# A change to a kernel

A Trainium2 kernel in raw Bass. Each change is traced through the code before it is run; then its result is given, and at the end why.

## The inputs

From the reference program:

~~~python
kernel_name = 'mk_adaln_d1_jaxref_r8_b23a58'
~~~

The reference program's inputs, by name, type and shape:

~~~text
L0_attn_x: float32 [2, 2048, 128]
L0_attn_Wi: float32 [384, 128]
L0_attn_conv_w: float32 [192, 1, 4]
L0_attn_conv_b: float32 [192]
L0_attn_Wg: float32 [384, 192]
L0_attn_bg: float32 [384]
L0_attn_forget_base: float32 [192]
L0_attn_Wo: float32 [128, 192]
L0_ffn_centroids: float32 [8, 128]
L0_ffn_ln_g: float32 [8, 128]
L0_ffn_ln_b: float32 [8, 128]
L0_ffn_w1: float32 [8, 128, 512]
L0_ffn_b1: float32 [8, 512]
L0_ffn_w2: float32 [8, 512, 128]
L0_ffn_b2: float32 [8, 128]
L0_c: float32 [2, 128]
L0_wmod: float32 [128, 768]
~~~

## The kernel

This version passes the check below. Parts that the changes do not touch are left out, as marked.

~~~python
from contextlib import ExitStack
import concourse.bass as bass
from concourse import mybir
ALU = mybir.AluOpType
ACT = mybir.ActivationFunctionType
AX = mybir.AxisListType
F32 = mybir.dt.float32
BF16 = mybir.dt.bfloat16
I32 = mybir.dt.int32
U32 = mybir.dt.uint32
P = 128
EPS = 1e-5
CONV_B, BG_F, BG_I, FORGET, CONV_W, LN_G, LN_B, COND, CENT, SMALL = 0, 3, 6, 9, 12, 24, 32, 40, 42, 50
def ge(eng, sem, value):
    if isinstance(value, int) and value <= 0:
        return
    eng.wait_ge(sem, value)
def ge_apart(eng, sem, value, passed):
    ge(eng, sem, value)
    if not isinstance(value, int):
        eng.sem_inc(passed, 1)
def adaln_block_kernel(nc, x_d, WiT_d, WgT_d, WoT_d, small_d, w1_d, b1_d, w2_d, b2_d, wmod_d, out_d):
    B, T, D = x_d.shape
    HID = WgT_d.shape[0]
    E, _, F = w1_d.shape
    TC = 512
    NC = T // TC
    NJ = TC // P
    NI = B * NJ
    NT = B * T // P
    HH = HID - P
    FJ = F // P
    G = 3
    NP = NT + E - 1
    RING = 4
    PAY = 2 * D + 4
    NM = 4 * G
    assert B == 2 and HH == 64 and D == P and T % TC == 0 and (NP - 3) % RING == 0
    ctx = ExitStack()
    with ctx:
        def sb(name, shape, dt=F32):
            return ctx.enter_context(nc.sbuf_tensor(name, shape, dt))
        def ps(name):
            return ctx.enter_context(nc.psum_tensor(name, [P, 512], F32))
        def sem(name):
            return ctx.enter_context(nc.semaphore(name))
        rows_d = nc.dram_tensor("rows_d", [B * T, PAY], F32, kind="Internal").ap()
        WiT = sb("WiT", [P, 2 * HID])
        WgA = sb("WgA", [P, 2 * HID])
        WgH = sb("WgH", [P, 2 * HID])
        WgD = sb("WgD", [P, 2, P])
# ... lines 52 to 55 left out
        small = sb("small", [P, SMALL])
# ... lines 57 to 80 left out
        bgh = sb("bgh", [P, 2 * G])
        xs = sb("xs", [P, NC, NI, D])
        up = sb("up", [P, G, 3 + T])
        uc = sb("uc", [P, G, TC])
        gg = sb("gg", [P, G, T])
        n1 = sb("n1", [P, NI, D])
        hT = sb("hT", [P, B, TC])
# ... lines 88 to 91 left out
        tf = sb("tf", [P, G, TC])
        ti = sb("ti", [P, G, TC])
        av = sb("av", [P, G, TC])
        bt = sb("bt", [P, G, TC])
        vx = sb("vx", [P, G, TC])
# ... lines 97 to 100 left out
        h2T = sb("h2T", [P, NI, P])
# ... lines 102 to 105 left out
        O = sb("O", [P, B, NC * NJ, E], BF16)
# ... lines 107 to 125 left out
        eoi = sb("eoi", [P, NP], I32)
# ... lines 127 to 135 left out
        hs = h2T[:, 0:FJ, :].rearrange("p j f -> p (j f)")
        hTs = h2T[:, FJ:2 * FJ, :].rearrange("p j f -> p (j f)")
        psT = [ps("psT0"), ps("psT1")]
        psM = [ps(f"psM{i}") for i in range(4)]
        psO = [ps("psO0"), ps("psO1")]
        psH, psHT, psY = psM[0], psM[1], [psM[2], psM[3]]
        s_small, s_wmod, s_wi, s_wg, s_wo = sem("small_in"), sem("wmod_in"), sem("wi_in"), sem("wg_in"), sem("wo_in")
        s_x = [sem(f"x{c}_in") for c in range(NC)]
        s_ew, s_out = sem("experts_in"), sem("out_written")
        s_id0, s_const, s_zero, s_iota = sem("ident_zeroed"), sem("ident"), sem("zeroed"), sem("iotas")
        s_cond, s_silu, s_siluB, s_mod, s_modev = sem("cond_tanh"), sem("silu"), sem("siluB"), sem("mod_mm"), sem("mod_copied")
        s_prep, s_dexp, s_decay, s_wog, s_wgd = sem("prep"), sem("decay_exp"), sem("decay"), sem("wo_gated"), sem("wg_diag")
# ... lines 148 to 151 left out
        s_n1, s_xt, s_hT = sem("n1"), sem("x_turned"), sem("hT")
        s_mm, s_ev = sem("proj_mm"), sem("proj_read")
        s_conv, s_a, s_sq, s_y, s_beta = sem("conv"), sem("alpha"), sem("alpha_sq"), sem("one_less_sq"), sem("beta")
        s_v, s_xin, s_scan, s_carry, s_g = sem("gated_beta"), sem("rec_in"), sem("scan"), sem("carry"), sem("gelu_h")
        s_op, s_x1, s_n2, s_h2m, s_h2 = sem("wo_mm"), sem("x1"), sem("n2"), sem("h2_scaled"), sem("h2")
        s_rm, s_r, s_xn = sem("gb_h2"), sem("resid"), sem("xn")
        s_h2p, s_h2T, s_aff, s_am, s_ar = sem("h2_turned"), sem("h2T"), sem("aff_mm"), sem("aff_max"), sem("aff_read")
        s_rt, s_O, s_row = sem("route_steps"), sem("onehot"), sem("rows_written")
        s_cnt, s_tab, s_tabA, s_idx, s_tabs = sem("counts_mm"), sem("table_steps"), sem("slot_onehots"), sem("index_mm"), sem("tables")
        s_passed = [sem(f"{e}_passed") for e in ("dve", "pool", "sp")]
# ... lines 162 to 167 left out
        s_ta, s_gs, s_t2, s_o = sem("page_tanh"), sem("page_gate"), sem("page_yg"), sem("page_out")
        def tm(s):
            return bass.ds(s * TC, TC)
        def bc(ap, n):
            return ap.unsqueeze(1).to_broadcast([P, n, ap.shape[-1]])
        block = ctx.enter_context(nc.Block())
        @block.sync
        def _(sp):
# ... lines 176 to 193 left out
            def store_rows(c):
                ge_apart(sp, s_xn, NI * c + NI, s_passed[2])
                ge_apart(sp, s_r, 2 * c + 2, s_passed[2])
                ge_apart(sp, s_rt, 3 * c + 1, s_passed[2])
                for b in range(B):
                    sp.dma_start(rows_d[bass.ds(b * T + c * TC, TC), :].rearrange("(j p) d -> p j d", p=P),
                                 pay[:, b * NJ:(b + 1) * NJ, :]).then_inc(s_row, 16)
            store_rows(0)
            with sp.Fori(1, NC - 1) as c:
                store_rows(c)
            sp.wait_ge(s_conv, 12 * NC)
            sp.dma_start(w2.rearrange("p (n d) -> p n d", d=D),
                         w2_d.rearrange("e (j p) d -> p (e j) d", p=P)).then_inc(s_ew, 16)
            sp.wait_ge(s_g, NC)
            sp.dma_start(b1B, b1_d.partition_broadcast(P)).then_inc(s_ew, 16)
            store_rows(NC - 1)
            sp.wait_ge(s_row, 16 * B * NC)
        @block.tensor
        def _(pe):
# ... lines 213 to 219 left out
                pe.matmul(psM[b][:, :], siluB[:, b, :], wmod[:, 2 * D:6 * D], start=True, stop=True).then_inc(s_mod, 1)
            def turn_x(c):
                for b in range(B):
                    ge(pe, s_n1, NI * c + NJ * (b + 1))
                    if isinstance(c, int) and c == 0:
                        pe.wait_ge(s_modev, 4)
                    for j in range(NJ):
                        mm = pe.transpose(psT[b][:, j * P:(j + 1) * P], n1[:, b * NJ + j, :], ident[:, :])
                    mm.then_inc(s_xt, 1)
            def project(c, k, parts):
                ge(pe, s_ev, NM * c + k - 3)
                for out, lhsT, rhs, start, stop in parts:
                    mm = pe.matmul(out, lhsT, rhs, start=start, stop=stop, skip_group_check=True)
                mm.then_inc(s_mm, 1)
            def project_in(c):
                ge(pe, s_hT, 2 * c + 2)
                for k in range(6):
                    ch = HID * (1 - k // 3)
                    ring = psM[k % 4]
                    g = k % 3
                    if g < 2:
                        project(c, k, [(ring[:, :], WiT[:, ch:ch + P], hT[:, g, :], True, True)])
                    else:
                        project(c, k, [(ring[b * HH:(b + 1) * HH, :], WiT[:, ch + P:ch + HID], hT[:, b, :], True, True)
                                       for b in range(B)])
            def project_gates(c):
                ge(pe, s_conv, 12 * c + 12)
                for k in range(6, 12):
                    o = HID * ((k - 6) // 3)
                    ring = psM[k % 4]
                    g = k % 3
                    if g < 2:
                        half = slice(g * HH, (g + 1) * HH)
                        project(c, k, [(ring[:, :], WgA[:, o:o + P], uc[:, g, :], True, False),
                                       (ring[:, :], WgH[half, o:o + P], uc[half, 2, :], False, True)])
                    else:
                        project(c, k, [(ring[:, :], WgD[:, (k - 6) // 3, :], uc[:, 2, :], True, False)]
                                + [(ring[b * HH:(b + 1) * HH, :], WgA[:, o + P:o + HID], uc[:, b, :], False, True)
                                   for b in range(B)])
            def project_out(c):
                ge(pe, s_g, c + 1)
                ge(pe, s_ar, c)
                for b in range(B):
                    half = slice(b * HH, (b + 1) * HH)
                    for j in range(NJ):
                        out = psO[b][:, j * D:(j + 1) * D]
                        pe.matmul(out, gh[:, b, j * P:(j + 1) * P], WoAg[:, b, :], start=True, stop=False)
                        mm = pe.matmul(out, gh[half, 2, j * P:(j + 1) * P], WoHg[half, :], start=False, stop=True)
                    mm.then_inc(s_op, 1)
            def affinities(c):
                for b in range(B):
                    ge(pe, s_h2, 2 * c + b + 1)
                    for j in range(NJ):
                        mm = pe.transpose(psT[b][:, j * P:(j + 1) * P], h2[:, b * NJ + j, :], ident[:, :])
                    mm.then_inc(s_h2p, 1)
                ge(pe, s_x1, 2 * c + 2)
                for b in range(B):
                    ge(pe, s_h2T, 2 * c + b + 1)
                    for j in range(NJ):
                        i = b * NJ + j
                        mm = pe.matmul(psO[0][:, i * E:(i + 1) * E], h2T[:, i, :], small[:, CENT:CENT + E],
                                       start=True, stop=True)
                mm.then_inc(s_aff, 1)
            pe.wait_ge(s_const, 1)
# ... lines 284 to 286 left out
            pe.wait_ge(s_wg, 48)
            pe.wait_ge(s_wgd, 4)
            project_gates(0)
            pe.wait_ge(s_wog, 3)
            with pe.Fori(1, NC) as c:
                turn_x(c)
                project_in(c)
                project_out(c - 1)
                project_gates(c)
                affinities(c - 1)
            project_out(NC - 1)
            affinities(NC - 1)
            onehots = O[:, :, :, :].rearrange("p b t e -> p (b t e)")
            pe.wait_ge(s_O, 2 * NC)
            pe.matmul(psM[0][:, 0:NT * E], below[:, :], onehots, start=True, stop=True).then_inc(s_cnt, 1)
# ... lines 302 to 305 left out
                mm = pe.matmul(psM[2][:, 0:2 * NP], slotA[:, t, :], pageR[:, t, :, :].rearrange("p a n -> p (a n)"),
                               start=(t == 0), stop=(t == NT - 1))
            mm.then_inc(s_idx, 1)
            def expert(k):
                return pe.value_load(eoi[0:1, bass.ds(k, 1)], min_val=0, max_val=E - 1)
            def turn_page(k, q, lap):
                pe.wait_ge(s_gat[q], 16 * (lap + 1))
                ge(pe, s_pxT, k)
                pe.transpose(psT[0][:, 0:P], pg[:, q, 0:D], ident[:, :]).then_inc(s_pt, 1)
            def up_page(k, e):
                pe.wait_ge(s_pxT, k + 1)
                ge(pe, s_ph, k)
                pe.matmul(psH[:, :], xT, w1[:, bass.ds(e * F, F)], start=True, stop=True).then_inc(s_p1, 1)
# ... lines 319 to 324 left out
            def down_page(k, q, lap, e):
                pe.wait_ge(s_phT, k + 1)
                ge(pe, s_t1[q % 2], 2 * lap + q // 2)
                for j in range(FJ):
                    mm = pe.matmul(psY[q % 2][:, 0:D], hTs[:, j * P:(j + 1) * P], w2[:, bass.ds(e * F + j * D, D)],
                                   start=(j == 0), stop=(j == FJ - 1))
                mm.then_inc(s_p2, 1)
            pe.wait_ge(s_tabs, 3)
            pe.wait_ge(s_ew, 64)
            turn_page(0, 0, 0)
            up_page(0, expert(0))
            turn_page(1, 1, 0)
            def page(k, q, lap, last=NP):
                turn_h(k)
                if not isinstance(k, int) or k + 1 < NP:
                    up_page(k + 1, expert(k + 1))
                if not isinstance(k, int) or k + 2 < NP:
                    turn_page(k + 2, (q + 2) % RING, lap + (q + 2) // RING)
                down_page(k, q, lap, expert(k))
            for k in range(RING):
                page(k, k, 0)
            with pe.Fori(1, NP // RING) as lap:
                for q in range(RING):
                    page(lap * RING + q, q, lap)
            for k in range(NP // RING * RING, NP):
                page(k, k % RING, k // RING)
        @block.scalar
        def _(act):
            act.wait_ge(s_small, 16)
# ... lines 354 to 356 left out
            def scale_hT(c):
                for b in range(B):
                    ge(act, s_xt, 2 * c + b + 1)
                    ge(act, s_mm, NM * (c - 1) + 6)
                    act.activation(hT[:, b, :], psT[b][:, :], ACT.Identity, bias=modT[:, b:b + 1],
                                   scale=modT[:, 2 + b:3 + b]).then_inc(s_hT, 1)
            def read_in(c):
                for g in range(G):
                    ge(act, s_mm, NM * c + g + 1)
                    act.activation(up[:, g, bass.ds(c * TC + 3, TC)], psM[g][:, :], ACT.Copy).then_inc(s_ev, 1)
                for g in range(G):
                    ge(act, s_mm, NM * c + 3 + g + 1)
                    act.activation(gg[:, g, tm(c)], psM[(3 + g) % 4][:, :], ACT.Gelu).then_inc(s_ev, 1)
            def read_gates(c):
                for k in range(6, 12):
                    g = k % 3
                    ge(act, s_mm, NM * c + k + 1)
                    if k == 9:
                        ge(act, s_v, c)
                    act.activation((tf if k < 9 else ti)[:, g, :], psM[k % 4][:, :], ACT.Tanh,
                                   bias=bgh[:, k - 6:k - 5], scale=0.5).then_inc(s_ev, 1)
            def alpha_beta(c):
                ge(act, s_scan, 3 * c)
                for g in range(G):
                    ge(act, s_ev, NM * c + 7 + g)
                    act.activation(av[:, g, :], tf[:, g, :], ACT.Exp, bias=decay[:, 4, g:g + 1],
                                   scale=decay[:, 4, g:g + 1]).then_inc(s_a, 1)
                ge(act, s_a, 3 * c + 3)
                act.activation(tf[:, :, :], av[:, :, :], ACT.Square).then_inc(s_sq, 1)
                ge(act, s_y, c + 1)
                act.activation(bt[:, :, :], bt[:, :, :], ACT.Sqrt, bias=epsc[:, :]).then_inc(s_beta, 1)
            def copy_h2T(c):
                for b in range(B):
                    ge(act, s_h2p, 2 * c + b + 1)
                    ge(act, s_aff, c)
                    act.activation(h2T[:, b * NJ:(b + 1) * NJ, :].rearrange("p j t -> p (j t)"), psT[b][:, :],
                                   ACT.Copy).then_inc(s_h2T, 1)
            act.wait_ge(s_modev, 2)
            scale_hT(0)
            act.wait_ge(s_zero, 1)
            read_in(0)
            act.wait_ge(s_prep, 5)
            read_gates(0)
            act.wait_ge(s_decay, 8)
            act.wait_ge(s_iota, 1)
            alpha_beta(0)
            with act.Fori(1, NC) as c:
                scale_hT(c)
                read_in(c)
                read_gates(c)
                copy_h2T(c - 1)
                alpha_beta(c)
            copy_h2T(NC - 1)
            def expert(k):
                return act.value_load(eoi[0:1, bass.ds(k, 1)], min_val=0, max_val=E - 1)
            def scale_page(k):
                e = expert(k)
                act.wait_ge(s_pt, k + 1)
                ge(act, s_p1, k)
                act.activation(xT, psT[0][:, 0:P], ACT.Identity, bias=small[:, bass.ds(LN_B + e, 1)],
                               scale=small[:, bass.ds(LN_G + e, 1)]).then_inc(s_pxT, 1)
            def page(k, q, lap):
                act.wait_ge(s_pht, k + 1)
                ge(act, s_p2, k)
                act.activation(hTs, psHT[:, :], ACT.Relu).then_inc(s_phT, 1)
                if not isinstance(k, int) or k + 2 < NP:
                    scale_page(k + 2)
                act.wait_ge(s_gat[q], 16 * (lap + 1))
                ge(act, s_al[q % 2], 2 * lap + q // 2)
                act.activation(ta[:, q % 2:q % 2 + 1], pg[:, q, 2 * D:2 * D + 1], ACT.Tanh, scale=0.5).then_inc(s_ta, 1)
            act.wait_ge(s_tabs, 3)
            scale_page(0)
            scale_page(1)
            for k in range(RING):
                page(k, k, 0)
            with act.Fori(1, NP // RING) as lap:
                for q in range(RING):
                    page(lap * RING + q, q, lap)
            for k in range(NP // RING * RING, NP):
                page(k, k % RING, k // RING)
        @block.vector
        def _(dve):
            v = dve
# ... lines 440 to 463 left out
            def ln_stats(n, c, tile):
                for i in range(NI):
                    v.bn_stats(st[:, n, i, :], tile(i)).then_inc(s_st[n], 1)
                ge_apart(v, s_st[n], NI * c + NI, s_passed[0])
                for i in range(NI):
                    v.bn_aggr(mv[:, n, i, :], st[:, n, i, :]).then_inc(s_mv[n], 1)
            def ln_out(n, c, tile, out, done):
                ge(v, s_rs[n], c + 1)
                for i in range(NI):
                    v.tensor_scalar(out(i), tile(i), mv[:, n, i, 0:1], rs[:, n, i:i + 1], ALU.subtract,
                                    ALU.mult).then_inc(done, 1)
            def ln1(c):
                ln_stats(0, c, lambda i: xs[:, c, i, :])
                ge(v, s_xt, 2 * c)
                ln_out(0, c, lambda i: xs[:, c, i, :], lambda i: n1[:, i, :], s_n1)
            def conv(c):
                ge(v, s_ev, NM * c + 3)
                for g in range(G):
                    v.tensor_scalar(uc[:, g, :], up[:, g, bass.ds(c * TC + 3, TC)],
                                    small[:, CONV_W + 9 + g:CONV_W + 10 + g], small[:, CONV_B + g:CONV_B + g + 1],
                                    ALU.mult, ALU.add).then_inc(s_conv, 1)
                for n in range(1, 4):
                    for g in range(G):
                        ge(v, s_conv, 12 * c + 3 * n + g - 2)
                        w = CONV_W + 3 * (3 - n) + g
                        v.scalar_tensor_tensor(out=uc[:, g, :], in0=up[:, g, bass.ds(c * TC + 3 - n, TC)],
                                               scalar=small[:, w:w + 1], in1=uc[:, g, :], op0=ALU.mult,
                                               op1=ALU.add).then_inc(s_conv, 1)
            def residual(c):
                for b in range(B):
                    ge(v, s_op, 2 * c + b + 1)
                    xb = xs[:, c, b * NJ:(b + 1) * NJ, :].rearrange("p j d -> p (j d)")
                    v.tensor_tensor(xb, xb, psO[b][:, :], ALU.add).then_inc(s_x1, 1)
                ge_apart(v, s_x1, 2 * c + 2, s_passed[0])
                ln_stats(1, c, lambda i: xs[:, c, i, :])
                ge(v, s_h2p, 2 * c)
                ge(v, s_rm, 2 * c)
                ln_out(1, c, lambda i: xs[:, c, i, :], lambda i: h2[:, i, :], s_n2)
                for b in range(B):
                    ge(v, s_h2m, 2 * c + b + 1)
                    hb = h2[:, b * NJ:(b + 1) * NJ, :]
                    v.tensor_tensor(hb, hb, bc(sbB[:, b, :], NJ), ALU.add).then_inc(s_h2, 1)
                ge(v, s_h2, 2 * c + 2)
                ln_stats(2, c, lambda i: h2[:, i, :])
                ge(v, s_row, 16 * B * c)
                ln_out(2, c, lambda i: h2[:, i, :], lambda i: pay[:, i, 0:D], s_xn)
                for b in range(B):
                    ge(v, s_rm, 2 * c + b + 1)
                    rb = pay[:, b * NJ:(b + 1) * NJ, D:2 * D]
                    v.tensor_tensor(rb, rb, xs[:, c, b * NJ:(b + 1) * NJ, :], ALU.add).then_inc(s_r, 1)
            def recur(c):
                ge(v, s_beta, c + 1)
                v.scalar_tensor_tensor(out=vx[:, :, :], in0=ti[:, :, :], scalar=1.0, in1=bt[:, :, :],
                                       op0=ALU.add, op1=ALU.mult).then_inc(s_v, 1)
                ge(v, s_xin, c + 1)
                ge(v, s_g, c)
                for g in range(G):
                    if isinstance(c, int) and c == 0:
                        first = 0.0
                    else:
                        first = hc[:, g:g + 1]
                        if g == 0:
                            ge(v, s_carry, c)
                    v.tensor_tensor_scan(hh[:, g, :], av[:, g, :], vx[:, g, :], first, ALU.mult,
                                         ALU.add).then_inc(s_scan, 1)
                ge(v, s_scan, 3 * c + 3)
                v.tensor_copy(hc[:, :], hh[:, :, TC - 1]).then_inc(s_carry, 1)
            def route(c):
                ge(v, s_aff, c + 1)
                aff = psO[0][:, 0:NI * E].rearrange("p (i e) -> p i e", e=E)
                v.tensor_reduce(am[:, :], aff, AX.X, ALU.max).then_inc(s_am, 1)
                ge(v, s_am, c + 1)
                v.tensor_copy(pay[:, :, 2 * D], am[:, :]).then_inc(s_rt, 1)
                v.tensor_tensor(oh[:, 0, :, :], aff, am[:, :].unsqueeze(2).to_broadcast([P, NI, E]),
                                ALU.is_equal).then_inc(s_ar, 1)
                ge(v, s_ar, c + 1)
                v.tensor_tensor(oh[:, 1, :, :], oh[:, 0, :, :], bc(iotaE[:, :], NI), ALU.mult).then_inc(s_rt, 1)
                ge(v, s_rt, 3 * c + 2)
                v.tensor_reduce(em[:, :], oh[:, 1, :, :], AX.X, ALU.min).then_inc(s_rt, 1)
                ge(v, s_rt, 3 * c + 3)
                for b in range(B):
                    v.tensor_tensor(O[:, b, bass.ds(c * NJ, NJ), :], bc(iotaE[:, :], NJ),
                                    em[:, b * NJ:(b + 1) * NJ].unsqueeze(2).to_broadcast([P, NJ, E]),
                                    ALU.is_equal).then_inc(s_O, 1)
            v.wait_ge(s_x[0], 32)
            ln1(0)
            v.wait_ge(s_wg, 48)
            v.wait_ge(s_zero, 1)
            for n in range(2):
# ... lines 553 to 592 left out
            prep(v.tensor_tensor(acc, acc, s, ALU.mult))
            v.scalar_tensor_tensor(out=acc, in0=acc, scalar=-8.0, in1=decay[:, 3, :], op0=ALU.mult,
                                   op1=ALU.add).then_inc(s_decay, 1)
            recur(0)
            for c in range(1, NC):
                v.wait_ge(s_x[c], 32)
            with v.Fori(1, NC) as c:
                ln1(c)
                conv(c)
                residual(c - 1)
                recur(c)
                route(c - 1)
            residual(NC - 1)
            route(NC - 1)
            tb = [0]
            def tab(ins):
                ins.then_inc(s_tab, 1)
                tb[0] += 1
                v.wait_ge(s_tab, tb[0])
# ... lines 612 to 660 left out
            tab(v.tensor_tensor(val[:, 3, :], val[:, 3, :], val[:, 2, :], ALU.add))
            tab(v.tensor_scalar(isb1[:, :], val[:, 2, :], float(T), None, ALU.is_ge))
            v.tensor_copy(sidx[:, :], val[:, 3, :]).then_inc(s_tabs, 1)
            def expert(k):
                return v.value_load(eoi[0:1, bass.ds(k, 1)], min_val=0, max_val=E - 1)
            def bias_h(k):
                e = expert(k)
                v.wait_ge(s_p1, k + 1)
                ge(v, s_pht, k)
                v.tensor_tensor(hs, psH[:, :], b1B[:, bass.ds(e * F, F)], ALU.add).then_inc(s_ph, 1)
            def page(k, q, lap):
                if not isinstance(k, int) or k + 1 < NP:
                    bias_h(k + 1)
                two = q % 2
                v.tensor_scalar(gs[:, two, :], gbdiff[:, :], isb1[:, bass.ds(k, 1)], None, ALU.mult).then_inc(s_gs, 1)
                v.wait_ge(s_ta, k + 1)
                v.tensor_scalar(al[:, two:two + 1], ta[:, two:two + 1], 1.0, 0.5, ALU.add, ALU.mult).then_inc(s_al[two], 1)
                v.wait_ge(s_gs, 2 * k + 1)
                v.tensor_tensor(gs[:, two, :], gs[:, two, :], gbB[:, 0, :], ALU.add).then_inc(s_gs, 1)
                e = expert(k)
                v.wait_ge(s_p2, k + 1)
                v.tensor_tensor(t1[:, two, :], psY[two][:, 0:D], b2B[:, bass.ds(e * D, D)], ALU.add).then_inc(s_t1[two], 1)
                v.wait_ge(s_t1[two], 2 * lap + q // 2 + 1)
# ... lines 684 to 690 left out
                v.tensor_tensor(og[:, q, :], t1[:, two, :], pg[:, q, D:2 * D], ALU.add).then_inc(s_o, 1)
            v.wait_ge(s_tabs, 3)
            v.wait_ge(s_ew, 64)
            bias_h(0)
            for k in range(RING):
                page(k, k, 0)
            with v.Fori(1, NP // RING) as lap:
                for q in range(RING):
                    page(lap * RING + q, q, lap)
            for k in range(NP // RING * RING, NP):
                page(k, k % RING, k // RING)
        @block.gpsimd
        def _(pool):
            g = pool
# ... lines 705 to 715 left out
            def rstd(n, c):
                ge_apart(g, s_mv[n], NI * c + NI, s_passed[1])
                g.tensor_scalar(ve[:, n, :], mv[:, n, :, 1], EPS, None, ALU.add).then_inc(s_ve[n], 1)
                ge(g, s_ve[n], c + 1)
                g.tensor_tensor(rs[:, n, :], ve[:, n, :], mhalf[:, :], ALU.pow).then_inc(s_rs[n], 1)
            def modulate(c):
                rstd(1, c)
                for b in range(B):
                    ge(g, s_n2, NI * c + NJ * (b + 1))
                    hb = h2[:, b * NJ:(b + 1) * NJ, :]
                    g.tensor_tensor(hb, hb, bc(cbB[:, b, :], NJ), ALU.mult).then_inc(s_h2m, 1)
                ge(g, s_row, 16 * B * c)
                rstd(2, c)
                for b in range(B):
                    ge(g, s_h2, 2 * c + b + 1)
                    g.tensor_tensor(pay[:, b * NJ:(b + 1) * NJ, D:2 * D], h2[:, b * NJ:(b + 1) * NJ, :],
                                    bc(gbB[:, b, :], NJ), ALU.mult).then_inc(s_rm, 1)
            def recur(c):
                ge(g, s_sq, c + 1)
                ge_apart(g, s_v, c, s_passed[1])
                g.tensor_scalar(bt[:, :, :], tf[:, :, :], -1.0, 1.0, ALU.mult, ALU.add).then_inc(s_y, 1)
                ge(g, s_v, c + 1)
                g.tensor_tensor(vx[:, :, :], vx[:, :, :], uc[:, :, :], ALU.mult).then_inc(s_xin, 1)
                ge(g, s_scan, 3 * c + 3)
                ge(g, s_op, 2 * c)
                g.tensor_tensor(gh[:, :, :], gg[:, :, tm(c)], hh[:, :, :], ALU.mult).then_inc(s_g, 1)
# ... lines 742 to 748 left out
            g.iota(iotaT[:, :], pattern=[[1, NT]], base=0, channel_multiplier=0, allow_small_or_imprecise_dtypes=True)
            g.iota(part1[:, :], pattern=[[0, 1]], base=1, channel_multiplier=1, allow_small_or_imprecise_dtypes=True)
            g.memset(onesf[:, :], 1.0).then_inc(s_iota, 1)
            recur(0)
            with g.Fori(1, NC) as c:
                rstd(0, c)
                modulate(c - 1)
                recur(c)
            modulate(NC - 1)
            def gather(k, q):
                g.tensor_copy(gix[:, q:q + 1], gidx[:, bass.ds(k, 1)]).then_inc(s_gix, 1)
                ge_apart(g, s_gix, k + 1, s_passed[1])
# ... lines 761 to 783 left out
def kernel(**inputs):
# ... lines 785 to 790 left out
    H = a["L0_attn_Wg"].shape[1]
    bg = a["L0_attn_bg"]
    cw = a["L0_attn_conv_w"][:, 0, :]
    small = _np.concatenate(
        [groups(a["L0_attn_conv_b"]), groups(bg[:H]), groups(bg[H:]), groups(a["L0_attn_forget_base"])]
        + [groups(cw[:, k]) for k in range(cw.shape[1])]
        + [a["L0_ffn_ln_g"].T, a["L0_ffn_ln_b"].T, a["L0_c"].T, a["L0_ffn_centroids"].T], axis=1)
# ... lines 798 to 804 left out
    args = [nc.dram_tensor(n, v.shape, mybir.dt.from_np(v.dtype), kind="ExternalInput").ap() for n, v in arrays.items()]
    shape = a["L0_attn_x"].shape
    out = nc.dram_tensor("out", (shape[0] * shape[1], shape[2]), F32, kind="ExternalOutput").ap()
# ... lines 808 to 811 left out
~~~

## The check

Each version is built for the chip and then run in the instruction-level simulator with its race detector on. The run must end, and the outputs must be finite and agree with the reference within bounds. A version can fail by a data race, a semaphore race, a deadlock, NaN or inf, wrong values, a read of memory that it has not written, or a refusal by the build. The simulator fills memory that was never written with NaN and refuses most reads of bytes that still belong to an earlier tile. The race detector takes semaphore waits and drains, with what follows from them, as order. Queue order serves between TensorE's matmuls and transposes, except in the row-tile case below; on another engine it does not order a compute instruction's write after an earlier compute instruction's read, whatever the distance. It also counts as data races, when nothing orders them, two engines on one PSUM bank and 32-partition quadrant, reads included; two matmuls from different row tiles of one tiling mode into one bank and quadrant; and two Pool instructions in which different Q7 cores both read or both write the same 16 partitions, the cores being counted from each operand's start partition. A wait on an engine's compute instruction covers its earlier compute instructions. Most reads of SBUF or PSUM bytes last written under another tensor's name are refused, padding included.

## Change 1, to the kernel above

~~~diff
--- before.py
+++ after.py
@@ -136,9 +136,10 @@
         hs = h2T[:, 0:FJ, :].rearrange("p j f -> p (j f)")
         hTs = h2T[:, FJ:2 * FJ, :].rearrange("p j f -> p (j f)")
         psT = [ps("psT0"), ps("psT1")]
-        psM = [ps(f"psM{i}") for i in range(4)]
+        psM = [ps(f"psM{g}") for g in range(G)]
+        psA = ps("psA")
         psO = [ps("psO0"), ps("psO1")]
-        psH, psHT, psY = psM[0], psM[1], [psM[2], psM[3]]
+        psH, psHT, psY = psM[0], psM[1], [psO[0], psO[1]]
         s_small, s_wmod, s_wi, s_wg, s_wo = sem("small_in"), sem("wmod_in"), sem("wi_in"), sem("wg_in"), sem("wo_in")
         s_x = [sem(f"x{c}_in") for c in range(NC)]
         s_ew, s_out = sem("experts_in"), sem("out_written")
@@ -168,6 +169,9 @@
         s_ta, s_gs, s_t2, s_o = sem("page_tanh"), sem("page_gate"), sem("page_yg"), sem("page_out")
         def tm(s):
             return bass.ds(s * TC, TC)
+        def experts(eng, k, n):
+            return nc.values_load_multi_w_load_instructions(eoi[0:1, bass.ds(k, n)], engines=[eng.engine], min_val=0,
+                                                            max_val=E - 1)[1]
         def bc(ap, n):
             return ap.unsqueeze(1).to_broadcast([P, n, ap.shape[-1]])
         block = ctx.enter_context(nc.Block())
@@ -198,15 +202,15 @@
                 for b in range(B):
                     sp.dma_start(rows_d[bass.ds(b * T + c * TC, TC), :].rearrange("(j p) d -> p j d", p=P),
                                  pay[:, b * NJ:(b + 1) * NJ, :]).then_inc(s_row, 16)
-            store_rows(0)
-            with sp.Fori(1, NC - 1) as c:
+            for c in range(NC - 2):
                 store_rows(c)
             sp.wait_ge(s_conv, 12 * NC)
             sp.dma_start(w2.rearrange("p (n d) -> p n d", d=D),
                          w2_d.rearrange("e (j p) d -> p (e j) d", p=P)).then_inc(s_ew, 16)
             sp.wait_ge(s_g, NC)
             sp.dma_start(b1B, b1_d.partition_broadcast(P)).then_inc(s_ew, 16)
-            store_rows(NC - 1)
+            for c in range(NC - 2, NC):
+                store_rows(c)
             sp.wait_ge(s_row, 16 * B * NC)
         @block.tensor
         def _(pe):
@@ -220,6 +224,7 @@
                 pe.matmul(psM[b][:, :], siluB[:, b, :], wmod[:, 2 * D:6 * D], start=True, stop=True).then_inc(s_mod, 1)
             def turn_x(c):
                 for b in range(B):
+                    ge(pe, s_h2T, 2 * (c - 3) + b + 1)
                     ge(pe, s_n1, NI * c + NJ * (b + 1))
                     if isinstance(c, int) and c == 0:
                         pe.wait_ge(s_modev, 4)
@@ -227,7 +232,7 @@
                         mm = pe.transpose(psT[b][:, j * P:(j + 1) * P], n1[:, b * NJ + j, :], ident[:, :])
                     mm.then_inc(s_xt, 1)
             def project(c, k, parts):
-                ge(pe, s_ev, NM * c + k - 3)
+                ge(pe, s_ev, NM * c + k - G + 1)
                 for out, lhsT, rhs, start, stop in parts:
                     mm = pe.matmul(out, lhsT, rhs, start=start, stop=stop, skip_group_check=True)
                 mm.then_inc(s_mm, 1)
@@ -235,7 +240,7 @@
                 ge(pe, s_hT, 2 * c + 2)
                 for k in range(6):
                     ch = HID * (1 - k // 3)
-                    ring = psM[k % 4]
+                    ring = psM[k % G]
                     g = k % 3
                     if g < 2:
                         project(c, k, [(ring[:, :], WiT[:, ch:ch + P], hT[:, g, :], True, True)])
@@ -246,7 +251,7 @@
                 ge(pe, s_conv, 12 * c + 12)
                 for k in range(6, 12):
                     o = HID * ((k - 6) // 3)
-                    ring = psM[k % 4]
+                    ring = psM[k % G]
                     g = k % 3
                     if g < 2:
                         half = slice(g * HH, (g + 1) * HH)
@@ -258,7 +263,7 @@
                                    for b in range(B)])
             def project_out(c):
                 ge(pe, s_g, c + 1)
-                ge(pe, s_ar, c)
+                ge(pe, s_x1, 2 * c)
                 for b in range(B):
                     half = slice(b * HH, (b + 1) * HH)
                     for j in range(NJ):
@@ -266,18 +271,20 @@
                         pe.matmul(out, gh[:, b, j * P:(j + 1) * P], WoAg[:, b, :], start=True, stop=False)
                         mm = pe.matmul(out, gh[half, 2, j * P:(j + 1) * P], WoHg[half, :], start=False, stop=True)
                     mm.then_inc(s_op, 1)
-            def affinities(c):
+            def turn_h2(c):
                 for b in range(B):
                     ge(pe, s_h2, 2 * c + b + 1)
+                    ge(pe, s_hT, 2 * min(c + 2, NC - 1) + b + 1)
                     for j in range(NJ):
                         mm = pe.transpose(psT[b][:, j * P:(j + 1) * P], h2[:, b * NJ + j, :], ident[:, :])
                     mm.then_inc(s_h2p, 1)
-                ge(pe, s_x1, 2 * c + 2)
+            def affinities(c):
+                ge(pe, s_ar, c)
                 for b in range(B):
                     ge(pe, s_h2T, 2 * c + b + 1)
                     for j in range(NJ):
                         i = b * NJ + j
-                        mm = pe.matmul(psO[0][:, i * E:(i + 1) * E], h2T[:, i, :], small[:, CENT:CENT + E],
+                        mm = pe.matmul(psA[:, i * E:(i + 1) * E], h2T[:, i, :], small[:, CENT:CENT + E],
                                        start=True, stop=True)
                 mm.then_inc(s_aff, 1)
             pe.wait_ge(s_const, 1)
@@ -287,15 +294,21 @@
             pe.wait_ge(s_wg, 48)
             pe.wait_ge(s_wgd, 4)
             project_gates(0)
-            pe.wait_ge(s_wog, 3)
-            with pe.Fori(1, NC) as c:
-                turn_x(c)
-                project_in(c)
-                project_out(c - 1)
-                project_gates(c)
-                affinities(c - 1)
-            project_out(NC - 1)
-            affinities(NC - 1)
+            for s in range(NC + 2):
+                if s < NC:
+                    if s:
+                        project_gates(s)
+                if s >= 2:
+                    turn_h2(s - 2)
+                if s + 1 < NC:
+                    turn_x(s + 1)
+                    project_in(s + 1)
+                if s >= 2:
+                    affinities(s - 2)
+                if 1 <= s <= NC:
+                    if s == 1:
+                        pe.wait_ge(s_wog, 3)
+                    project_out(s - 1)
             onehots = O[:, :, :, :].rearrange("p b t e -> p (b t e)")
             pe.wait_ge(s_O, 2 * NC)
             pe.matmul(psM[0][:, 0:NT * E], below[:, :], onehots, start=True, stop=True).then_inc(s_cnt, 1)
@@ -306,8 +319,6 @@
                 mm = pe.matmul(psM[2][:, 0:2 * NP], slotA[:, t, :], pageR[:, t, :, :].rearrange("p a n -> p (a n)"),
                                start=(t == 0), stop=(t == NT - 1))
             mm.then_inc(s_idx, 1)
-            def expert(k):
-                return pe.value_load(eoi[0:1, bass.ds(k, 1)], min_val=0, max_val=E - 1)
             def turn_page(k, q, lap):
                 pe.wait_ge(s_gat[q], 16 * (lap + 1))
                 ge(pe, s_pxT, k)
@@ -332,22 +343,25 @@
             pe.wait_ge(s_tabs, 3)
             pe.wait_ge(s_ew, 64)
             turn_page(0, 0, 0)
-            up_page(0, expert(0))
+            es = experts(pe, 0, RING + 1)
+            up_page(0, es[0])
             turn_page(1, 1, 0)
-            def page(k, q, lap, last=NP):
+            def page(k, q, lap, es):
                 turn_h(k)
                 if not isinstance(k, int) or k + 1 < NP:
-                    up_page(k + 1, expert(k + 1))
+                    up_page(k + 1, es[q + 1])
                 if not isinstance(k, int) or k + 2 < NP:
                     turn_page(k + 2, (q + 2) % RING, lap + (q + 2) // RING)
-                down_page(k, q, lap, expert(k))
+                down_page(k, q, lap, es[q])
             for k in range(RING):
-                page(k, k, 0)
+                page(k, k, 0, es)
             with pe.Fori(1, NP // RING) as lap:
+                es = experts(pe, lap * RING, RING + 1)
                 for q in range(RING):
-                    page(lap * RING + q, q, lap)
+                    page(lap * RING + q, q, lap, es)
+            es = experts(pe, NP // RING * RING, NP % RING)
             for k in range(NP // RING * RING, NP):
-                page(k, k % RING, k // RING)
+                page(k, k % RING, k // RING, es)
         @block.scalar
         def _(act):
             act.wait_ge(s_small, 16)
@@ -366,16 +380,16 @@
                     act.activation(up[:, g, bass.ds(c * TC + 3, TC)], psM[g][:, :], ACT.Copy).then_inc(s_ev, 1)
                 for g in range(G):
                     ge(act, s_mm, NM * c + 3 + g + 1)
-                    act.activation(gg[:, g, tm(c)], psM[(3 + g) % 4][:, :], ACT.Gelu).then_inc(s_ev, 1)
+                    act.activation(gg[:, g, tm(c)], psM[g][:, :], ACT.Gelu).then_inc(s_ev, 1)
             def read_gates(c):
                 for k in range(6, 12):
                     g = k % 3
                     ge(act, s_mm, NM * c + k + 1)
                     if k == 9:
                         ge(act, s_v, c)
-                    act.activation((tf if k < 9 else ti)[:, g, :], psM[k % 4][:, :], ACT.Tanh,
+                    act.activation((tf if k < 9 else ti)[:, g, :], psM[k % G][:, :], ACT.Tanh,
                                    bias=bgh[:, k - 6:k - 5], scale=0.5).then_inc(s_ev, 1)
-            def alpha_beta(c):
+            def alpha(c):
                 ge(act, s_scan, 3 * c)
                 for g in range(G):
                     ge(act, s_ev, NM * c + 7 + g)
@@ -383,6 +397,7 @@
                                    scale=decay[:, 4, g:g + 1]).then_inc(s_a, 1)
                 ge(act, s_a, 3 * c + 3)
                 act.activation(tf[:, :, :], av[:, :, :], ACT.Square).then_inc(s_sq, 1)
+            def beta(c):
                 ge(act, s_y, c + 1)
                 act.activation(bt[:, :, :], bt[:, :, :], ACT.Sqrt, bias=epsc[:, :]).then_inc(s_beta, 1)
             def copy_h2T(c):
@@ -396,44 +411,48 @@
             act.wait_ge(s_zero, 1)
             read_in(0)
             act.wait_ge(s_prep, 5)
-            read_gates(0)
-            act.wait_ge(s_decay, 8)
-            act.wait_ge(s_iota, 1)
-            alpha_beta(0)
-            with act.Fori(1, NC) as c:
-                scale_hT(c)
-                read_in(c)
-                read_gates(c)
-                copy_h2T(c - 1)
-                alpha_beta(c)
-            copy_h2T(NC - 1)
-            def expert(k):
-                return act.value_load(eoi[0:1, bass.ds(k, 1)], min_val=0, max_val=E - 1)
-            def scale_page(k):
-                e = expert(k)
+            for s in range(NC + 2):
+                if s < NC:
+                    read_gates(s)
+                if s >= 2:
+                    copy_h2T(s - 2)
+                if s + 1 < NC:
+                    scale_hT(s + 1)
+                if s < NC:
+                    if s == 0:
+                        act.wait_ge(s_decay, 8)
+                        act.wait_ge(s_iota, 1)
+                    alpha(s)
+                    beta(s)
+                if s + 1 < NC:
+                    read_in(s + 1)
+            def scale_page(k, e):
                 act.wait_ge(s_pt, k + 1)
                 ge(act, s_p1, k)
                 act.activation(xT, psT[0][:, 0:P], ACT.Identity, bias=small[:, bass.ds(LN_B + e, 1)],
                                scale=small[:, bass.ds(LN_G + e, 1)]).then_inc(s_pxT, 1)
-            def page(k, q, lap):
+            def page(k, q, lap, es):
                 act.wait_ge(s_pht, k + 1)
                 ge(act, s_p2, k)
                 act.activation(hTs, psHT[:, :], ACT.Relu).then_inc(s_phT, 1)
                 if not isinstance(k, int) or k + 2 < NP:
-                    scale_page(k + 2)
+                    scale_page(k + 2, es[q + 2])
                 act.wait_ge(s_gat[q], 16 * (lap + 1))
                 ge(act, s_al[q % 2], 2 * lap + q // 2)
                 act.activation(ta[:, q % 2:q % 2 + 1], pg[:, q, 2 * D:2 * D + 1], ACT.Tanh, scale=0.5).then_inc(s_ta, 1)
             act.wait_ge(s_tabs, 3)
-            scale_page(0)
-            scale_page(1)
+            es = experts(act, 0, RING + 2)
+            scale_page(0, es[0])
+            scale_page(1, es[1])
             for k in range(RING):
-                page(k, k, 0)
+                page(k, k, 0, es)
             with act.Fori(1, NP // RING) as lap:
+                es = experts(act, lap * RING, RING + 2)
                 for q in range(RING):
-                    page(lap * RING + q, q, lap)
+                    page(lap * RING + q, q, lap, es)
+            es = experts(act, NP // RING * RING, NP % RING)
             for k in range(NP // RING * RING, NP):
-                page(k, k % RING, k // RING)
+                page(k, k % RING, k // RING, es)
         @block.vector
         def _(dve):
             v = dve
@@ -472,10 +491,6 @@
                 for i in range(NI):
                     v.tensor_scalar(out(i), tile(i), mv[:, n, i, 0:1], rs[:, n, i:i + 1], ALU.subtract,
                                     ALU.mult).then_inc(done, 1)
-            def ln1(c):
-                ln_stats(0, c, lambda i: xs[:, c, i, :])
-                ge(v, s_xt, 2 * c)
-                ln_out(0, c, lambda i: xs[:, c, i, :], lambda i: n1[:, i, :], s_n1)
             def conv(c):
                 ge(v, s_ev, NM * c + 3)
                 for g in range(G):
@@ -494,27 +509,30 @@
                     ge(v, s_op, 2 * c + b + 1)
                     xb = xs[:, c, b * NJ:(b + 1) * NJ, :].rearrange("p j d -> p (j d)")
                     v.tensor_tensor(xb, xb, psO[b][:, :], ALU.add).then_inc(s_x1, 1)
-                ge_apart(v, s_x1, 2 * c + 2, s_passed[0])
-                ln_stats(1, c, lambda i: xs[:, c, i, :])
+                v.wait_ge(s_x1, 2 * c + 2)
+            def modulated(c):
                 ge(v, s_h2p, 2 * c)
                 ge(v, s_rm, 2 * c)
                 ln_out(1, c, lambda i: xs[:, c, i, :], lambda i: h2[:, i, :], s_n2)
+            def shifted(c):
                 for b in range(B):
                     ge(v, s_h2m, 2 * c + b + 1)
                     hb = h2[:, b * NJ:(b + 1) * NJ, :]
                     v.tensor_tensor(hb, hb, bc(sbB[:, b, :], NJ), ALU.add).then_inc(s_h2, 1)
                 ge(v, s_h2, 2 * c + 2)
                 ln_stats(2, c, lambda i: h2[:, i, :])
+            def rows(c):
                 ge(v, s_row, 16 * B * c)
                 ln_out(2, c, lambda i: h2[:, i, :], lambda i: pay[:, i, 0:D], s_xn)
                 for b in range(B):
                     ge(v, s_rm, 2 * c + b + 1)
                     rb = pay[:, b * NJ:(b + 1) * NJ, D:2 * D]
                     v.tensor_tensor(rb, rb, xs[:, c, b * NJ:(b + 1) * NJ, :], ALU.add).then_inc(s_r, 1)
-            def recur(c):
+            def gate_input(c):
                 ge(v, s_beta, c + 1)
                 v.scalar_tensor_tensor(out=vx[:, :, :], in0=ti[:, :, :], scalar=1.0, in1=bt[:, :, :],
                                        op0=ALU.add, op1=ALU.mult).then_inc(s_v, 1)
+            def recur(c):
                 ge(v, s_xin, c + 1)
                 ge(v, s_g, c)
                 for g in range(G):
@@ -530,7 +548,7 @@
                 v.tensor_copy(hc[:, :], hh[:, :, TC - 1]).then_inc(s_carry, 1)
             def route(c):
                 ge(v, s_aff, c + 1)
-                aff = psO[0][:, 0:NI * E].rearrange("p (i e) -> p i e", e=E)
+                aff = psA[:, 0:NI * E].rearrange("p (i e) -> p i e", e=E)
                 v.tensor_reduce(am[:, :], aff, AX.X, ALU.max).then_inc(s_am, 1)
                 ge(v, s_am, c + 1)
                 v.tensor_copy(pay[:, :, 2 * D], am[:, :]).then_inc(s_rt, 1)
@@ -546,7 +564,8 @@
                                     em[:, b * NJ:(b + 1) * NJ].unsqueeze(2).to_broadcast([P, NJ, E]),
                                     ALU.is_equal).then_inc(s_O, 1)
             v.wait_ge(s_x[0], 32)
-            ln1(0)
+            ln_stats(0, 0, lambda i: xs[:, 0, i, :])
+            ln_out(0, 0, lambda i: xs[:, 0, i, :], lambda i: n1[:, i, :], s_n1)
             v.wait_ge(s_wg, 48)
             v.wait_ge(s_zero, 1)
             for n in range(2):
@@ -593,17 +612,31 @@
             prep(v.tensor_tensor(acc, acc, s, ALU.mult))
             v.scalar_tensor_tensor(out=acc, in0=acc, scalar=-8.0, in1=decay[:, 3, :], op0=ALU.mult,
                                    op1=ALU.add).then_inc(s_decay, 1)
-            recur(0)
-            for c in range(1, NC):
-                v.wait_ge(s_x[c], 32)
-            with v.Fori(1, NC) as c:
-                ln1(c)
-                conv(c)
-                residual(c - 1)
-                recur(c)
-                route(c - 1)
-            residual(NC - 1)
-            route(NC - 1)
+            for s in range(NC + 2):
+                ahead = lambda i: xs[:, s + 1, i, :]
+                behind = lambda i: xs[:, s - 2, i, :]
+                if s >= 2:
+                    residual(s - 2)
+                    ln_stats(1, s - 2, behind)
+                if s + 1 < NC:
+                    v.wait_ge(s_x[s + 1], 32)
+                    ln_stats(0, s + 1, ahead)
+                if s >= 2:
+                    modulated(s - 2)
+                if s + 1 < NC:
+                    ge(v, s_xt, 2 * (s + 1))
+                    ln_out(0, s + 1, ahead, lambda i: n1[:, i, :], s_n1)
+                if s >= 2:
+                    shifted(s - 2)
+                    rows(s - 2)
+                if s < NC:
+                    gate_input(s)
+                if s + 1 < NC:
+                    conv(s + 1)
+                if s < NC:
+                    recur(s)
+                if s >= 2:
+                    route(s - 2)
             tb = [0]
             def tab(ins):
                 ins.then_inc(s_tab, 1)
@@ -661,23 +694,20 @@
             tab(v.tensor_tensor(val[:, 3, :], val[:, 3, :], val[:, 2, :], ALU.add))
             tab(v.tensor_scalar(isb1[:, :], val[:, 2, :], float(T), None, ALU.is_ge))
             v.tensor_copy(sidx[:, :], val[:, 3, :]).then_inc(s_tabs, 1)
-            def expert(k):
-                return v.value_load(eoi[0:1, bass.ds(k, 1)], min_val=0, max_val=E - 1)
-            def bias_h(k):
-                e = expert(k)
+            def bias_h(k, e):
                 v.wait_ge(s_p1, k + 1)
                 ge(v, s_pht, k)
                 v.tensor_tensor(hs, psH[:, :], b1B[:, bass.ds(e * F, F)], ALU.add).then_inc(s_ph, 1)
-            def page(k, q, lap):
+            def page(k, q, lap, es):
                 if not isinstance(k, int) or k + 1 < NP:
-                    bias_h(k + 1)
+                    bias_h(k + 1, es[q + 1])
                 two = q % 2
                 v.tensor_scalar(gs[:, two, :], gbdiff[:, :], isb1[:, bass.ds(k, 1)], None, ALU.mult).then_inc(s_gs, 1)
                 v.wait_ge(s_ta, k + 1)
                 v.tensor_scalar(al[:, two:two + 1], ta[:, two:two + 1], 1.0, 0.5, ALU.add, ALU.mult).then_inc(s_al[two], 1)
                 v.wait_ge(s_gs, 2 * k + 1)
                 v.tensor_tensor(gs[:, two, :], gs[:, two, :], gbB[:, 0, :], ALU.add).then_inc(s_gs, 1)
-                e = expert(k)
+                e = es[q]
                 v.wait_ge(s_p2, k + 1)
                 v.tensor_tensor(t1[:, two, :], psY[two][:, 0:D], b2B[:, bass.ds(e * D, D)], ALU.add).then_inc(s_t1[two], 1)
                 v.wait_ge(s_t1[two], 2 * lap + q // 2 + 1)
@@ -691,14 +721,17 @@
                 v.tensor_tensor(og[:, q, :], t1[:, two, :], pg[:, q, D:2 * D], ALU.add).then_inc(s_o, 1)
             v.wait_ge(s_tabs, 3)
             v.wait_ge(s_ew, 64)
-            bias_h(0)
+            es = experts(v, 0, RING + 1)
+            bias_h(0, es[0])
             for k in range(RING):
-                page(k, k, 0)
+                page(k, k, 0, es)
             with v.Fori(1, NP // RING) as lap:
+                es = experts(v, lap * RING, RING + 1)
                 for q in range(RING):
-                    page(lap * RING + q, q, lap)
+                    page(lap * RING + q, q, lap, es)
+            es = experts(v, NP // RING * RING, NP % RING)
             for k in range(NP // RING * RING, NP):
-                page(k, k % RING, k // RING)
+                page(k, k % RING, k // RING, es)
         @block.gpsimd
         def _(pool):
             g = pool
@@ -719,7 +752,6 @@
                 ge(g, s_ve[n], c + 1)
                 g.tensor_tensor(rs[:, n, :], ve[:, n, :], mhalf[:, :], ALU.pow).then_inc(s_rs[n], 1)
             def modulate(c):
-                rstd(1, c)
                 for b in range(B):
                     ge(g, s_n2, NI * c + NJ * (b + 1))
                     hb = h2[:, b * NJ:(b + 1) * NJ, :]
@@ -749,12 +781,15 @@
             g.iota(iotaT[:, :], pattern=[[1, NT]], base=0, channel_multiplier=0, allow_small_or_imprecise_dtypes=True)
             g.iota(part1[:, :], pattern=[[0, 1]], base=1, channel_multiplier=1, allow_small_or_imprecise_dtypes=True)
             g.memset(onesf[:, :], 1.0).then_inc(s_iota, 1)
-            recur(0)
-            with g.Fori(1, NC) as c:
-                rstd(0, c)
-                modulate(c - 1)
-                recur(c)
-            modulate(NC - 1)
+            for s in range(NC + 2):
+                if s >= 2:
+                    rstd(1, s - 2)
+                if s + 1 < NC:
+                    rstd(0, s + 1)
+                if s >= 2:
+                    modulate(s - 2)
+                if s < NC:
+                    recur(s)
             def gather(k, q):
                 g.tensor_copy(gix[:, q:q + 1], gidx[:, bass.ds(k, 1)]).then_inc(s_gix, 1)
                 ge_apart(g, s_gix, k + 1, s_passed[1])
~~~

### Trace

1. The hunks, in order.
 - PSUM: `psM` goes from four banks to three, `psA` is new, and `psY` becomes `[psO[0], psO[1]]`.
 - `experts` is new: it loads several entries of `eoi` for one engine.
 - Sync: `store_rows` is unrolled, with chunks NC-2 and NC-1 after the `w2` and `b1B` loads.
 - PE: `turn_x` also waits on `s_h2T`, the `project` ring is modulo G, `project_out` waits on `s_x1`, `turn_h2` is split from `affinities`, and a Python loop over `s` replaces `Fori`.
 - PE, ACT and DVE pages take `es[...]`.
 - ACT: `alpha_beta` is split in two, and its steps are reordered.
 - DVE: `ln1` goes, `residual` is cut into `residual`, `modulated`, `shifted` and `rows`, `gate_input` leaves `recur`, and there is a new step order.
 - Pool: `rstd(1, ...)` leaves `modulate`, with a new step order.

2. Banks: psT 2, psM 3, psA 1, psO 2 make 8. The Trainium skill's PSUM page gives eight banks per partition of 2 KiB, and each tile is [P, 512] F32, exactly one bank. It fits.

3. Ring of three: does `ge(pe, s_ev, NM * c + k - G + 1)` protect each bank? Job n = 12c+k uses bank n%3, since 12 is a multiple of 3. Its last user is job n-3, whose read makes `s_ev` n-2. The wait is for n-2. For n=3 it asks 1; for c=1, k=0 it asks 10, the read of job 9. ACT reads in(0), gates(0), in(1), gates(1), the order PE produces. This closes on that wait.

4. `psT` is shared by `turn_x(s+1)` and `turn_h2(s-2)`.
 - At s=2, `turn_h2(0)` waits for `s_hT` at 2*2+b+1, so `scale_hT(2)` has read half b. Then `turn_x(3)` waits for `s_h2T` at b+1, so `copy_h2T(0)` has read it.
 - At s=0 and s=1 the reader is `scale_hT(s)`, covered by `project_in(s)`'s `ge(pe, s_hT, 2 * c + 2)`.
 - At s=NC and NC+1 the last reader is `copy_h2T(s-3)`, which the previous `affinities` waited for. Closed.

5. `psO` and `psA`: `project_out(c)` overwrites psO after `s_x1` 2c, when `residual(c-1)` has read both halves. `affinities(c)` overwrites psA after `s_ar` c; `route(c-1)`'s reduce of psA is an earlier DVE instruction than the `s_ar` one, so it is covered. Pages write psO after `s_tabs` 3, far behind `residual(NC-1)`. Closed.

6. Expert indices. The tables in `small` give E=8, and the assert gives NP%4=3. First group: ACT uses up to `es[5]` of 6, PE and DVE up to `es[4]` of 5. In the last lap with base NP-7, six entries end at NP-2, inside `eoi`. The tail loads three and uses at most `es[2]`, because k+1 or k+2 is compared with NP. Each load follows `s_tabs` 3. The register cost of holding six values is not stated in the Trainium skill; no printed line shows an overflow.

7. Do the engines wait in a ring?
 - DVE step s begins with `residual(s-2)`, which needs `project_out(s-2)` of PE step s-1; that needs `s_g` from Pool step s-2.
 - `gate_input(s)` needs `beta(s)`, which needs `scale_hT(s+1)` first, hence `turn_x(s+1)`, hence `s_n1`, issued earlier in DVE step s.
 - `conv(s+1)` needs the first three reads of `read_in(s+1)`, which follow `beta(s)` and `project_in(s+1)`. None of these needs DVE's `recur(s)`.
 - Pool's `gh(s)` needs `s_op` 2s, given by PE's `project_out(s-1)` in step s, which needs `s_x1` 2(s-1), already given.
 - Sync's late stores: `rows(NC-1)` needs `store_rows(NC-2)`, which follows `s_conv` 12*NC and `s_g` NC, both reached by step NC-1. No cycle appears.

8. LayerNorm scratch. `bn_stats` rewrites `st[:, n]` after the earlier `ln_out` waited for `s_rs[n]`, whose Pool producer waited for all `bn_aggr`. `bn_aggr` rewrites `mv` after the `s_st` wait, which covers the older `ln_out`. Pool rewrites `rs` after `s_mv`. Moving the stages apart keeps those links.

9. `h2`: `ln_out(1, c)` waits for `s_h2p` 2c and `s_rm` 2c, and the DVE stats reads are behind `s_rs[2]`. `pay` is guarded by `s_row` 16*B*c on DVE and Pool alike. Closed.

10. `uc` is one buffer, `sb("uc", [P, G, TC])`, with three users: `conv` writes it, `project_gates` reads it, and Pool's `g.tensor_tensor(vx[:, :, :], vx[:, :, :], uc[:, :, :], ALU.mult).then_inc(s_xin, 1)` reads it. Formerly DVE issued `recur(c-1)`, containing `ge(v, s_xin, ...)`, before `conv(c)`. Now the order is `gate_input(s)`, `conv(s + 1)`, `recur(s)`. What holds conv(1) behind Pool's read for chunk 0?

11. Trip s=0. DVE's `gate_input(0)` makes `s_v` 1. Pool waits `ge(g, s_v, c + 1)`, i.e. 1, then reads vx and all of uc. DVE meanwhile goes to `conv(1)`, whose only wait before its writes is `ge(v, s_ev, NM * c + 3)`, i.e. 15. It then writes `uc[:, g, :]` by `tensor_scalar`. `s_xin` 1 is waited for only in `recur(0)`, after the conv.

12. Could `s_ev` 15 imply `s_xin` 1 indirectly? Increments 13 to 15 are ACT's `read_in(1)`. ACT came through `beta(0)`, which waits for `s_y` 1; that Pool instruction stands before the multiply. `read_in(1)` waits for `s_mm` 13 to 15, from `project_in(1)`, which needs `s_hT` 4 and ring reads. `scale_hT(1)` needs `s_xt` and `s_mm` 6; `turn_x(1)` needs `s_n1`, fed by `rstd(0, 1)`, which Pool issued before `recur(0)`. None leads to `s_xin` 1. PE's reads of uc are covered, since jobs 6 to 11 precede job 12; Pool's are not.

13. Middle trip s=1: `conv(2)` waits for `s_ev` 27 while Pool needs uc of chunk 1 for `s_xin` 2. ACT's path reaches only `s_y` 2. The last such trip, s=NC-2, is the same. The data could also come out wrong when conv overtakes the multiply, but the missing order exists on any timing.

14. Remaining places. `vx` is rewritten after `s_scan`, `av` by ACT after `s_scan` 3c, `bt` by Pool after `s_v` c, and `tf` after `beta(c-1)` saw `s_y`. The `hT` rewrite has `s_mm` 12(c-1)+6. The left-out lines at 302-305 and in `turn_h` are untouched and not needed for the finding.

15. Forecast: the banks, rings, indices and waits close. The missing order between Pool's read of `uc` (chunk s) and DVE's write of it in `conv(s + 1)` does not. It arises first at s=0, in the main phase, before any output. The race detector should report a data race on SBUF `uc`; wrong values would be only its timing-dependent consequence.

Verdict before the run: it fails with a data race (chance of passing: 4 in 100).

### Result

The version failed with a data race.

~~~text
RaceCondition: Single-core race (core 0)
READ(uc) without proper synchronization with prior op WRITE(uc) which is DVE instruction #120, but this READ is only synchronized with DVE instructions through #119.
Prior Instruction I-1931 : DVE TensorScalarPtr wait:S[proj_read]>=15 out=[dt.float32@uc_set:[[1536, 128], [1, 512]]] in=[dt.float32@up_set+515:[[6153, 128], [1, 512]], dt.float32@small_set+21:[[50, 128], [1, 1]], dt.float32@small_set:[[50, 128], [1, 1]]] op0=AluOpType.mult reverse0=False op1=AluOpType.add reverse1=False apply_transpose=False is_tensor_scalar_addr=False is_scalar_tensor_tensor=False is_tensor_tensor_scan=False negate_second_output=False  update:S[conv]++1
Current Instruction I-3064 :  PL TensorTensor wait:S[gated_beta]>=1 out=[dt.float32@vx_set:[[1536, 128], [1, 1536]]] in=[dt.float32@vx_set:[[1536, 128], [1, 1536]], dt.float32@uc_set:[[1536, 128], [1, 1536]]] op=AluOpType.mult  update:S[rec_in]++1
~~~

## Trying a fix

Steps 10 to 13 of the trace found this fault. DVE #120, I-1931, is the first write of `conv(1)`, gated by `proj_read` 15. Pool's I-3064, waiting only for `gated_beta` 1, reads `uc` for chunk 0. The write needs `s_xin` 1; in general `conv(c)` needs c.

~~~diff
--- before.py
+++ after.py
@@ -494,4 +494,5 @@
             def conv(c):
                 ge(v, s_ev, NM * c + 3)
+                ge(v, s_xin, c)
                 for g in range(G):
                     v.tensor_scalar(uc[:, g, :], up[:, g, bass.ds(c * TC + 3, TC)],
~~~

Each `conv(s + 1)` now follows Pool's multiply for chunk s, while `recur(s)` stays behind the convolution as the change intended. `gate_input(s)` is issued before the new wait, and Pool's earlier work in step s needs only earlier DVE work, so no cycle is expected. For chunk 0, `ge` emits nothing. The next `s_xin` increment needs the next `s_v`, after the wait. The remaining risk is a second fault in the page phase or against left-out lines. Chance of passing: 84 in 100.

The patched version passed the check.

The run confirms that no race is left, that no cycle of waits forms, and that the page phase passes with it; it was not run on a chip. The patch cures the fault: `ge(v, s_xin, c)` precedes all twelve writes of `uc` in `conv(c)`. It gives up the overlap of `conv(s + 1)` with Pool's multiply for chunk s, but keeps the new step order. No other printed place needs the same mend.

## Why change 1 failed

The rule is the stated check's: only waits and drains, with what follows from them, order accesses on two engines, so a write of a single buffer needs a wait or a drain that, directly or through what follows from it, puts the write after each earlier reader on another engine.

In the passing kernel `recur(c-1)`, whose `ge(v, s_xin, c + 1)` asks for c at that argument, stood before `conv(c)`.

The Trainium skill's architecture page says engines run in parallel, synchronised only by semaphores. On a chip, Pool could thus multiply chunk 0 by chunk 1's conv data (not run).

The trace in hindsight. The forecast was right, and by the real cause. Steps 10 to 12 decided it. Step 6 left the register cost of six loaded values open; the patched version keeps those loads and passes, so the build accepts them.

To carry over. When software pipelining moves a compute producer of the next chunk ahead of the consumer wait of the current one, list every reader of the single buffer it writes, on every engine, and check that each is ordered before the moved write by a wait or a drain, directly or through what follows from it; between compute instructions, queue order serves only for TensorE's matmuls and transposes, except two from different row tiles of one tiling mode into one bank and quadrant.
